# Per-state readiness counts in place of global drains of the layer-norm queues in the recurrent phase

A Trainium2 kernel in Tile, reviewed for correctness before it was run.

## The reference

~~~python
import numpy as np
import jax
import jax.numpy as jnp
def _softmax(x, axis=-1):
    return jax.nn.softmax(x, axis=axis)
def _gelu(x):
    return jax.nn.gelu(x, approximate=True)
def _silu(x):
    return jax.nn.silu(x)
def _sigmoid(x):
    return jax.nn.sigmoid(x)
def _layernorm(x, axis=-1, eps=1e-05):
    m = jnp.mean(x, axis=axis, keepdims=True)
    v = jnp.var(x, axis=axis, keepdims=True)
    return (x - m) / jnp.sqrt(v + eps)
def _scatter_add(tgt, idx, src, axis=0):
    return tgt.at[idx].add(src)
def _segment_sum(src, seg, n):
    return jax.ops.segment_sum(src, seg, n)
kernel_name = 'mk_pixart_resid_d1_seqx_r2_48d257'
def setup_inputs(seed: int=0):
    np.random.seed(seed)
    _w = jnp.asarray
    def _rec_inputs():
        import jax
        import jax.numpy as jnp
        _rk = jax.random.key(seed)
        x = 7.22e-05 + 1 * jax.random.normal(jax.random.fold_in(_rk, 1), (8, 512, 512), jnp.float32)
        _lenS = 512 - jax.random.randint(jax.random.fold_in(_rk, 7), (8,), 0, max(1, 512 // 4) + 1, jnp.int32)
        _lenS2 = 512 - jax.random.randint(jax.random.fold_in(_rk, 8), (8,), 0, max(1, 512 // 4) + 1, jnp.int32)
        _ctx_1024P = jax.random.normal(jax.random.fold_in(_rk, 11), (8, 16, 512), jnp.float32)
        _ctx_1024c = jax.random.dirichlet(jax.random.fold_in(_rk, 511), 0.3 * jnp.ones((16,), jnp.float32), (8, 512))
        _ctx_1024t = jnp.einsum('bsk,bkd->bsd', _ctx_1024c, _ctx_1024P)
        _ctx_1024t = _ctx_1024t * jax.lax.rsqrt(jnp.mean(jnp.square(_ctx_1024t)) + 1e-12) * 0.953939
        ctx_1024 = 5.54337e-07 + 0.0180436 * (_ctx_1024t + 0.3 * jax.random.normal(jax.random.fold_in(_rk, 611), (8, 512, 512), jnp.float32))
        cond_1024 = 0.000192168 + 0.0182672 * jax.random.normal(jax.random.fold_in(_rk, 12), (8, 512), jnp.float32)
        return (x, ctx_1024, cond_1024)
    x, ctx_1024, cond_1024 = _rec_inputs()
    def _L0_xcond_setup():
        import jax, jax.numpy as jnp
        import numpy as np
        B, S, H, L = (4, 1024, 512, 4)
        CLAMP_LO, CLAMP_HI = (1e-08, 1.0 - 1e-08)
        LN_EPS = 1e-05
        def _linear_scan(a, b):
            def combine(left, right):
                al, bl = left
                ar, br = right
                return (ar * al, ar * bl + br)
            _, h = jax.lax.associative_scan(combine, (a, b), axis=1)
            return h
        def _mingru(x, Wz, bz, Wh, bh):
            z = jax.nn.sigmoid(jnp.einsum('bsi,hi->bsh', x, Wz) + bz)
            h_tilde = jnp.tanh(jnp.einsum('bsi,hi->bsh', x, Wh) + bh)
            a = jnp.clip(1.0 - z, CLAMP_LO, CLAMP_HI)
            return _linear_scan(a, z * h_tilde)
        def _layernorm(x, gamma, beta):
            mu = jnp.mean(x, axis=-1, keepdims=True)
            var = jnp.mean(jnp.square(x - mu), axis=-1, keepdims=True)
            return (x - mu) * jax.lax.rsqrt(var + LN_EPS) * gamma + beta
        def _stack(x, Wz, bz, Wh, bh, gamma, beta):
            h = x
            for i in range(L):
                h_new = _mingru(h, Wz[i], bz[i], Wh[i], bh[i])
                if i > 0:
                    h_new = h_new + h
                h = _layernorm(h_new, gamma, beta)
            return h
        key = jax.random.key(seed)
        ks = jax.random.split(key, 13)
        s = 1.0 / np.sqrt(H)
        u = lambda k, shape: jax.random.uniform(k, shape, jnp.float32, -s, s)
        return {'x': jax.random.normal(ks[0], (B, S, H), jnp.float32), 'fwd_Wz': u(ks[1], (L, H, H)), 'fwd_bz': u(ks[2], (L, H)), 'fwd_Wh': u(ks[3], (L, H, H)), 'fwd_bh': u(ks[4], (L, H)), 'bwd_Wz': u(ks[5], (L, H, H)), 'bwd_bz': u(ks[6], (L, H)), 'bwd_Wh': u(ks[7], (L, H, H)), 'bwd_bh': u(ks[8], (L, H)), 'fusion_W': u(ks[9], (H, 2 * H)), 'fusion_b': u(ks[10], (H,)), 'ln_gamma': jnp.ones((H,), jnp.float32), 'ln_beta': jnp.zeros((H,), jnp.float32)}
    _L0_xcond_all = _L0_xcond_setup()
    _L0_xcond_in = {k: v for k, v in _L0_xcond_all.items() if k in ('fusion_W', 'fusion_b', 'ln_gamma', 'ln_beta')}
    del _L0_xcond_all
    def _L0_ffn_setup():
        import jax, jax.numpy as jnp
        import numpy as np
        EPS = 1e-06
        LN_EPS = 1e-05
        def _absmean_core(W):
            gamma = jnp.mean(jnp.abs(W)) + EPS
            Ws = W / gamma
            Wq = jnp.sign(Ws) * jnp.minimum(jnp.round(jnp.abs(Ws)), 1.0)
            return (Wq, gamma)
        @jax.custom_vjp
        def absmean(W):
            return _absmean_core(W)[0]
        def _absmean_fwd(W):
            Wq, gamma = _absmean_core(W)
            return (Wq, gamma)
        def _absmean_bwd(gamma, g):
            return (g / gamma,)
        absmean.defvjp(_absmean_fwd, _absmean_bwd)
        def layernorm(x, w, b, eps=LN_EPS):
            mu = jnp.mean(x, axis=-1, keepdims=True)
            var = jnp.mean((x - mu) ** 2, axis=-1, keepdims=True)
            return (x - mu) * jax.lax.rsqrt(var + eps) * w + b
        key = jax.random.key(seed)
        k1, k2, k3 = jax.random.split(key, 3)
        d, h = (512, 2048)
        B, T = (8, 1024)
        return {'x': jax.random.normal(k1, (B, T, d), jnp.float32), 'W_fc': jax.random.normal(k2, (h, d), jnp.float32), 'ln_w': jnp.ones((h,), jnp.float32), 'ln_b': jnp.zeros((h,), jnp.float32), 'W_proj': jax.random.normal(k3, (d, h), jnp.float32)}
    _L0_ffn_all = _L0_ffn_setup()
    _L0_ffn_in = {k: v for k, v in _L0_ffn_all.items() if k in ('W_fc', 'ln_w', 'ln_b', 'W_proj')}
    del _L0_ffn_all
    return {'x': x, 'ctx_1024': ctx_1024, 'cond_1024': cond_1024, 'L0_xcond_fusion_W': _L0_xcond_in['fusion_W'], 'L0_xcond_fusion_b': _L0_xcond_in['fusion_b'], 'L0_xcond_ln_gamma': _L0_xcond_in['ln_gamma'], 'L0_xcond_ln_beta': _L0_xcond_in['ln_beta'], 'L0_ffn_W_fc': _L0_ffn_in['W_fc'], 'L0_ffn_ln_w': _L0_ffn_in['ln_w'], 'L0_ffn_ln_b': _L0_ffn_in['ln_b'], 'L0_ffn_W_proj': _L0_ffn_in['W_proj']}
def reference(x, ctx_1024, cond_1024, L0_xcond_fusion_W, L0_xcond_fusion_b, L0_xcond_ln_gamma, L0_xcond_ln_beta, L0_ffn_W_fc, L0_ffn_ln_w, L0_ffn_ln_b, L0_ffn_W_proj):
    import jax
    import jax.numpy as jnp
    def _L0_xcond_ref(x, fwd_Wz, fwd_bz, fwd_Wh, fwd_bh, bwd_Wz, bwd_bz, bwd_Wh, bwd_bh, fusion_W, fusion_b, ln_gamma, ln_beta):
        import jax, jax.numpy as jnp
        import numpy as np
        B, S, H, L = (4, 1024, 512, 4)
        CLAMP_LO, CLAMP_HI = (1e-08, 1.0 - 1e-08)
        LN_EPS = 1e-05
        def _linear_scan(a, b):
            def combine(left, right):
                al, bl = left
                ar, br = right
                return (ar * al, ar * bl + br)
            _, h = jax.lax.associative_scan(combine, (a, b), axis=1)
            return h
        def _mingru(x, Wz, bz, Wh, bh):
            z = jax.nn.sigmoid(jnp.einsum('bsi,hi->bsh', x, Wz) + bz)
            h_tilde = jnp.tanh(jnp.einsum('bsi,hi->bsh', x, Wh) + bh)
            a = jnp.clip(1.0 - z, CLAMP_LO, CLAMP_HI)
            return _linear_scan(a, z * h_tilde)
        def _layernorm(x, gamma, beta):
            mu = jnp.mean(x, axis=-1, keepdims=True)
            var = jnp.mean(jnp.square(x - mu), axis=-1, keepdims=True)
            return (x - mu) * jax.lax.rsqrt(var + LN_EPS) * gamma + beta
        def _stack(x, Wz, bz, Wh, bh, gamma, beta):
            h = x
            for i in range(L):
                h_new = _mingru(h, Wz[i], bz[i], Wh[i], bh[i])
                if i > 0:
                    h_new = h_new + h
                h = _layernorm(h_new, gamma, beta)
            return h
        h_fwd = _stack(x, fwd_Wz, fwd_bz, fwd_Wh, fwd_bh, ln_gamma, ln_beta)
        h_bwd = _stack(jnp.flip(x, axis=1), bwd_Wz, bwd_bz, bwd_Wh, bwd_bh, ln_gamma, ln_beta)
        h_bwd = jnp.flip(h_bwd, axis=1)
        h_comb = jnp.concatenate([h_fwd, h_bwd], axis=-1)
        return jnp.einsum('bsi,hi->bsh', h_comb, fusion_W) + fusion_b
    def _L0_ffn_ref(x, W_fc, ln_w, ln_b, W_proj):
        import jax, jax.numpy as jnp
        import numpy as np
        EPS = 1e-06
        LN_EPS = 1e-05
        def _absmean_core(W):
            gamma = jnp.mean(jnp.abs(W)) + EPS
            Ws = W / gamma
            Wq = jnp.sign(Ws) * jnp.minimum(jnp.round(jnp.abs(Ws)), 1.0)
            return (Wq, gamma)
        @jax.custom_vjp
        def absmean(W):
            return _absmean_core(W)[0]
        def _absmean_fwd(W):
            Wq, gamma = _absmean_core(W)
            return (Wq, gamma)
        def _absmean_bwd(gamma, g):
            return (g / gamma,)
        absmean.defvjp(_absmean_fwd, _absmean_bwd)
        def layernorm(x, w, b, eps=LN_EPS):
            mu = jnp.mean(x, axis=-1, keepdims=True)
            var = jnp.mean((x - mu) ** 2, axis=-1, keepdims=True)
            return (x - mu) * jax.lax.rsqrt(var + eps) * w + b
        h = jnp.einsum('btd,hd->bth', x, absmean(W_fc))
        h = jax.nn.gelu(h, approximate=False)
        h = layernorm(h, ln_w, ln_b)
        return jnp.einsum('bth,dh->btd', h, absmean(W_proj))
    x = x + _L0_xcond_ref(_layernorm(x, axis=-1), ctx_1024, cond_1024, ctx_1024, cond_1024, ctx_1024, cond_1024, ctx_1024, cond_1024, L0_xcond_fusion_W, L0_xcond_fusion_b, L0_xcond_ln_gamma, L0_xcond_ln_beta)
    x = x + _L0_ffn_ref(_layernorm(x, axis=-1), L0_ffn_W_fc, L0_ffn_ln_w, L0_ffn_ln_b, L0_ffn_W_proj)
    return x
_drawn_inputs = setup_inputs
def setup_inputs(seed=0):
    import zlib
    import numpy as np
    out = dict(_drawn_inputs(seed))
    spreads = {'L0_xcond_ln_gamma': (1.0, 0.2),
     'L0_xcond_ln_beta': (0.0, 0.1),
     'L0_ffn_ln_w': (1.0, 0.2),
     'L0_ffn_ln_b': (0.0, 0.1)}
    factors = {}
    for name, (base, spread) in spreads.items():
        noise = np.random.default_rng([zlib.crc32(name.encode()), seed]).standard_normal(out[name].shape)
        drawn = base * np.exp(spread * noise) if base else spread * noise
        out[name] = jnp.asarray(drawn.astype(out[name].dtype))
    for name, factor in factors.items():
        out[name] = (out[name] * factor).astype(out[name].dtype)
    return out
~~~

## The kernel before

This version passed the check below.

~~~python
from contextlib import ExitStack
import concourse.bass as bass
import concourse.tile as tile
from concourse import mybir
from concourse.bass import ts
from concourse.masks import make_identity
from concourse._compat import with_exitstack
F32 = mybir.dt.float32
F32R = mybir.dt.float32r
AF = mybir.ActivationFunctionType
ALU = mybir.AluOpType
AX = mybir.AxisListType
PSUM = bass.MemoryType.PSUM
P = 128
LN_EPS = 1e-5
Q_EPS = 1e-6
CLAMP_LO = 1e-8
CLAMP_HI = 1.0 - 1e-8
@with_exitstack
def kernel_body(
    ctx: ExitStack,
    tc: tile.TileContext,
    x: bass.AP,
    gru_wT: bass.AP,
    gru_b: bass.AP,
    fus_wT: bass.AP,
    fus_b: bass.AP,
    gamma: bass.AP,
    beta: bass.AP,
    fc_wT: bass.AP,
    ffn_ln_w: bass.AP,
    ffn_ln_b: bass.AP,
    proj_wT: bass.AP,
    out: bass.AP,
):
    nc = tc.nc
    B, S, H = x.shape
    L = gru_wT.shape[0]
    F = fc_wT.shape[1]
    NC_ = H // P
    NT = S // P
    NF = F // P
    NQ = F // 512
    NP_ = NF // NC_
    const = ctx.enter_context(tc.tile_pool(name="const", bufs=1))
    small = ctx.enter_context(tc.tile_pool(name="small", bufs=8))
    wpool = ctx.enter_context(tc.tile_pool(name="wts", bufs=1))
    hp = ctx.enter_context(tc.tile_pool(name="h", bufs=6))
    dram = ctx.enter_context(tc.tile_pool(name="x1", bufs=1, space=bass.MemoryType.DRAM))
    rec = ExitStack()
    ctx.push(rec)
    fusp = rec.enter_context(tc.tile_pool(name="fus", bufs=1))
    tokp = rec.enter_context(tc.tile_pool(name="tok", bufs=11))
    xsp = rec.enter_context(tc.tile_pool(name="xs", bufs=9))
    stgp = rec.enter_context(tc.tile_pool(name="stg", bufs=4))
    x1 = [[dram.tile([P, H], F32, tag=f"x1_{b}_{t}", name=f"x1_{b}_{t}") for t in range(NT)] for b in range(B)]
    gw = [wpool.tile([P, NC_, H], F32, tag=f"w{l}", name=f"gw{l}") for l in range(L)]
    xs = {}
    def load_x(use, b, t):
        xs[use, b, t] = xsp.tile([P, H], F32, tag="xs", name=f"x{use}_{b}_{t}")
        nc.sync.dma_start(out=xs[use, b, t], in_=x[b, ts(t, P), :])
    def load_gw(l):
        nc.scalar.dma_start(out=gw[l], in_=gru_wT[l].rearrange("(c p) h -> p c h", p=P))
    gb = const.tile([P, L, NC_], F32, name="gb")
    gam = const.tile([P, NC_], F32, name="gam")
    bet = const.tile([P, NC_], F32, name="bet")
    fb = const.tile([P, H], F32, name="fb")
    lnw = const.tile([P, NF], F32, name="lnw")
    lnb = const.tile([P, NF], F32, name="lnb")
    for t in range(NT):
        load_x("n", 0, t)
    load_gw(0)
    nc.scalar.dma_start(out=gb, in_=gru_b)
    nc.scalar.dma_start(out=gam, in_=gamma)
    nc.scalar.dma_start(out=bet, in_=beta)
    for t in range(NT):
        load_x("n", 1, t)
    fw = fusp.tile([P, 2 * NC_, H], F32, name="fw")
    nc.scalar.dma_start(out=fb, in_=fus_b.broadcast_to([P, H]))
    nc.scalar.dma_start(out=fw, in_=fus_wT.rearrange("(c p) h -> p c h", p=P))
    for l in range(1, L):
        load_gw(l)
    nc.scalar.dma_start(out=lnw, in_=ffn_ln_w)
    nc.scalar.dma_start(out=lnb, in_=ffn_ln_b)
    ident = const.tile([P, P], F32, name="ident")
    make_identity(nc, ident)
    ones = const.tile([P, P], F32, name="ones")
    nc.vector.memset(ones, 1.0)
    mhalf = const.tile([P, 1], F32, name="mhalf")
    nc.vector.memset(mhalf, -0.5)
    ngb = const.tile([P, L, NC_], F32, name="ngb")
    def stats(parts, name, rs=None):
        st = small.tile([P, NQ, 6], F32, tag="st", name=f"st_{name}")
        for i, p in enumerate(parts):
            nc.vector.bn_stats(st[:, i, :], p)
        mv = small.tile([P, 2], F32, tag="mv", name=f"mv_{name}")
        nc.vector.bn_aggr(mv, st[:, : len(parts), :].rearrange("p n s -> p (n s)"))
        ve = small.tile([P, 1], F32, tag="ve", name=f"ve_{name}")
        nc.vector.tensor_scalar(ve, mv[:, 1:2], LN_EPS, None, ALU.add)
        if rs is None:
            rs = small.tile([P, 1], F32, tag="rs", name=f"rs_{name}")
        nc.gpsimd.tensor_tensor(rs, ve, mhalf, ALU.pow)
        return mv[:, 0:1], rs
    def normalise(dst, src, mu_rs):
        nc.vector.tensor_scalar(dst, src, mu_rs[0], mu_rs[1], ALU.subtract, ALU.mult)
    def ternary(dst, w, hi_lo):
        nc.vector.tensor_scalar(dst, w, hi_lo[1], None, ALU.is_lt)
        nc.vector.scalar_tensor_tensor(dst, w, hi_lo[0], dst.bitcast(F32), ALU.is_gt, ALU.subtract)
    def fc_part(i):
        return fc_wT[ts(i % NC_, P), ts(i // NC_, 512)]
    def proj_part(i):
        return proj_wT[ts(i, P), :]
    NW = NQ * NC_
    fcq, pwq = [], []
    with rec, tc.manual_schedule():
        zp = rec.enter_context(tc.tile_pool(name="z", bufs=14))
        gp = rec.enter_context(tc.tile_pool(name="gate", bufs=3))
        ps_u = rec.enter_context(tc.tile_pool(name="ps_u", bufs=3, space=PSUM))
        ps_t = rec.enter_context(tc.tile_pool(name="ps_t", bufs=3, space=PSUM))
        ps_f = rec.enter_context(tc.tile_pool(name="ps_f", bufs=2, space=PSUM))
        nc.vector.tensor_scalar(ngb, gb, -1.0, None, ALU.mult)
        now = [0]
        state = {}
        xT = {}
        rsv = {}
        turns, backs = [], []
        class Tokens(list):
            def append(self, tile_):
                super().append(tile_)
                self.at = now[0] + 2
        def ready(at):
            if isinstance(at, Tokens):
                return len(at) == NT and at.at <= now[0]
            return at <= now[0]
        def shares(cap_t, cap_b):
            mid, last = [], []
            for q, cap in ((turns, cap_t), (backs, cap_b)):
                for _ in range(cap):
                    if not q or not ready(q[0][0]):
                        break
                    m, e = q.pop(0)[1]()
                    if m is not None:
                        mid.append(m)
                    last.append(e)
            return mid, last
        def tokens(source, tok, rs, name):
            def go():
                src = source()
                mu, r = stats([src], name, rs)
                if tok is None:
                    return None, lambda: None
                nmr = small.tile([P, 1], F32, tag="nmr", name=f"nmr_{name}")
                def mid():
                    nc.vector.scalar_tensor_tensor(nmr, mu, -1.0, r, ALU.mult, ALU.mult)
                def last():
                    tile_ = tokp.tile([P, H], F32, tag="tok", name=f"tok_{name}")
                    nc.scalar.activation(tile_, src, AF.Identity, bias=nmr, scale=r)
                    tok.append(tile_)
                return mid, last
            return go
        def turned(zs, t, name):
            def source():
                pt = ps_t.tile([P, H], F32, tag="pt", name=f"pt_{name}")
                for c in range(NC_):
                    nc.tensor.transpose(pt[:, ts(c, P)], zs[c][:, ts(t, P)], ident)
                return pt
            return source
        def back(toks, dst, c, affine, name):
            def go():
                pf = ps_f.tile([P, S], F32, tag="pf", name=f"pf_{name}")
                for t in range(NT):
                    nc.tensor.transpose(pf[:, ts(t, P)], toks[t][:, ts(c, P)], ident)
                def last():
                    if affine:
                        nc.scalar.activation(
                            dst()[:, c, :], pf, AF.Identity,
                            bias=bet[:, c : c + 1], scale=gam[:, c : c + 1],
                        )
                    else:
                        nc.scalar.copy(dst()[:, c, :], pf)
                return None, last
            return go
        def norm(s, zs, tag):
            toks, at = Tokens(), now[0]
            def dst():
                if s not in state:
                    state[s] = hp.tile([P, NC_, S], F32, tag="h", name=f"h_{s[0]}{s[1]}")
                return state[s]
            for t in range(NT):
                turns.append([at + 1, tokens(turned(zs, t, f"{tag}_{t}"), toks, None, f"{tag}_{t}")])
            for c in range(NC_):
                backs.append([toks, back(toks, dst, c, True, f"{tag}_{c}")])
        def norm_last(s, tag):
            rsv[s] = small.tile([P, NT], F32, tag="rsv", name=f"rsv_{tag}")
            zs = [state[s][:, c, :] for c in range(NC_)]
            for t in range(NT):
                turns.append([now[0] + 1, tokens(turned(zs, t, f"{tag}_{t}"), None, rsv[s][:, t : t + 1], f"{tag}_{t}")])
        def norm_x(b, at, gap):
            toks = Tokens()
            def dst():
                if b not in xT:
                    xT[b] = hp.tile([P, NC_, S], F32, tag="h", name=f"xT_{b}")
                return xT[b]
            for t in range(NT):
                xturns.append([at + gap * t, tokens(lambda t=t: xs["n", b, t], toks, None, f"x{b}_{t}")])
            for c in range(NC_):
                xbacks.append([toks, back(toks, dst, c, False, f"x{b}_{c}")])
        xturns, xbacks = [], []
        def x_shares():
            mid, last = [], []
            for q in (xturns, xbacks):
                if q and ready(q[0][0]):
                    m, e = q.pop(0)[1]()
                    if m is not None:
                        mid.append(m)
                    last.append(e)
            return mid, last
        extra = []
        def slot(work=None, cap_t=1, cap_b=1):
            end = work() if work is not None else None
            mid, last = shares(cap_t, cap_b)
            m, e = x_shares()
            if end is not None:
                end(mid + m)
            else:
                for f in mid + m:
                    f()
            for f in last + e:
                f()
            if extra and extra[0][0] <= now[0]:
                extra.pop(0)[1]()
            now[0] += 1
        def gates(h, l, o, name, scans):
            def work():
                u = ps_u.tile([P, S], F32, tag="u", name=f"u_{name}")
                for c in range(NC_):
                    nc.tensor.matmul(
                        u, lhsT=gw[l][:, c, ts(o, P)], rhs=h[:, c, :],
                        start=(c == 0), stop=(c == NC_ - 1),
                    )
                z = zp.tile([P, S], F32, tag="z", name=f"z_{name}")
                t = gp.tile([P, S], F32, tag="t", name=f"t_{name}")
                a = gp.tile([P, S], F32, tag="a", name=f"a_{name}")
                nc.scalar.activation(a, u, AF.Sigmoid, bias=ngb[:, l, o : o + 1], scale=-1.0)
                nc.scalar.activation(z, u, AF.Sigmoid, bias=gb[:, l, o : o + 1])
                nc.scalar.activation(t, u, AF.Tanh, bias=gb[:, l, o : o + 1])
                def end(mid):
                    nc.vector.tensor_scalar(a, a, CLAMP_HI, CLAMP_LO, ALU.min, ALU.max)
                    nc.vector.tensor_tensor(z, z, t, ALU.mult)
                    for f in mid:
                        f()
                    scans(a, z)
                return end
            return work
        def scan(dst, a, z, backward):
            d = slice(None, None, -1) if backward else slice(None)
            nc.vector.tensor_tensor_scan(dst[:, d], a[:, d], z[:, d], 0.0, ALU.mult, ALU.add)
        def first_layer(b):
            zf, zb = [], []
            h = xT[b]
            for o in range(NC_):
                def scans(a, z, o=o):
                    f = zp.tile([P, S], F32, tag="z", name=f"zf_{b}_{o}")
                    scan(f, a, z, False)
                    scan(z, a, z, True)
                    zf.append(f)
                    zb.append(z)
                slot(gates(h, 0, o, f"{b}_0_{o}", scans))
            state[b, 0] = xT.pop(b)
            now[0] -= 1
            norm((b, 0), zf, f"{b}0_0")
            norm((b, 1), zb, f"{b}1_0")
            now[0] += 1
        def layer(s, l):
            zs = []
            h = state[s]
            for o in range(NC_):
                def scans(a, z, o=o):
                    scan(z, a, z, s[1] == 1)
                    zs.append(z)
                    if l < L - 1:
                        nc.vector.tensor_tensor(z, z, h[:, o, :], ALU.add)
                    elif o == NC_ - 1:
                        for c in range(NC_):
                            nc.vector.tensor_tensor(h[:, c, :], zs[c], h[:, c, :], ALU.add)
                slot(gates(h, l, o, f"{s[0]}{s[1]}_{l}_{o}", scans))
            now[0] -= 1
            if l < L - 1:
                norm(s, zs, f"{s[0]}{s[1]}_{l}")
            else:
                norm_last(s, f"{s[0]}{s[1]}_{l}")
            now[0] += 1
        def fusion(b):
            hs = [state.pop((b, 0)), state.pop((b, 1))]
            rs = [rsv.pop((b, 0)), rsv.pop((b, 1))]
            for t in range(NT):
                def work(t=t):
                    xt = xs["f", b, t]
                    nc.vector.tensor_tensor(xt, xt, fb, ALU.add)
                    pus = []
                    for d in range(2):
                        pu = ps_u.tile([P, H], F32, tag="u", name=f"pu_{b}_{t}_{d}")
                        for c in range(NC_):
                            nc.tensor.matmul(
                                pu, lhsT=hs[d][:, c, ts(t, P)], rhs=fw[:, d * NC_ + c, :],
                                start=(c == 0), stop=(c == NC_ - 1),
                            )
                        pus.append(pu)
                    def end(mid):
                        for f in mid:
                            f()
                        for d in range(2):
                            nc.vector.scalar_tensor_tensor(
                                xt, pus[d], rs[d][:, t : t + 1], xt, ALU.mult, ALU.add
                            )
                        nc.sync.dma_start(out=x1[b][t], in_=xt)
                    return end
                slot(work, 2, 2)
        def settle(*keys):
            while any(k not in state for k in keys) or turns or backs:
                slot(None, 2, 2)
        sums = {n: const.tile([P, NW], F32, name=f"sums_{n}") for n in ("fc", "pw")}
        limits = {}
        def staged(part, i, name):
            w = stgp.tile([P, 512], F32, tag="stg", name=f"{name}_{i}")
            nc.sync.dma_start(out=w, in_=part(i))
            return w
        def absolute(part, i, name):
            w = staged(part, i, f"{name}a")
            nc.scalar.activation(w, w, AF.Abs, accum_out=sums[name][:, i : i + 1])
        def threshold(name):
            tot = const.tile([P, 1], F32, name=f"tot_{name}")
            nc.vector.tensor_reduce(tot, sums[name], AX.X, ALU.add)
            pth = ps_u.tile([P, 512], F32, tag="u", name=f"pth_{name}")
            nc.tensor.matmul(pth[:, 0:1], lhsT=ones, rhs=tot, start=True, stop=True)
            absmean = const.tile([P, 1], F32, name=f"absmean_{name}")
            nc.vector.tensor_scalar(absmean, pth[:, 0:1], 1.0 / (H * F), Q_EPS, ALU.mult, ALU.add)
            hi = const.tile([P, 1], F32, name=f"hi_{name}")
            nc.vector.tensor_scalar(hi, absmean, 0.5, None, ALU.mult)
            lo = const.tile([P, 1], F32, name=f"lo_{name}")
            nc.vector.tensor_scalar(lo, absmean, -0.5, None, ALU.mult)
            limits[name] = (hi, lo)
        def quantised(made, part, i, name, new):
            if i % NC_ == 0:
                made.append(new(i // NC_))
            w = staged(part, i, f"{name}b")
            ternary(made[-1][:, i % NC_, :], w, limits[name])
        def new_fc(i):
            return wpool.tile([P, NC_, 512], F32R, tag=f"w{i}", name=f"fcq{i}")
        def new_pw(i):
            return hp.tile([P, NP_, 512], F32R, tag="h", name=f"pwq{i}")
        def fold_fusion():
            pb = ps_u.tile([P, H], F32, tag="u", name="pb")
            for k in range(2 * NC_):
                c = k % NC_
                nc.tensor.matmul(
                    pb, lhsT=bet[:, c : c + 1].broadcast_to([P, P]), rhs=fw[:, k, :],
                    start=(k == 0), stop=(k == 2 * NC_ - 1),
                )
            nc.vector.tensor_tensor(fb, pb, fb, ALU.add)
            for k in range(2 * NC_):
                c = k % NC_
                nc.vector.tensor_scalar(fw[:, k, :], fw[:, k, :], gam[:, c : c + 1], None, ALU.mult)
            for d in range(2):
                pm = ps_u.tile([P, H], F32, tag="u", name=f"pm_{d}")
                for c in range(NC_):
                    nc.tensor.matmul(
                        pm, lhsT=ones, rhs=fw[:, d * NC_ + c, :], start=(c == 0), stop=(c == NC_ - 1),
                    )
                for c in range(NC_):
                    w = fw[:, d * NC_ + c, :]
                    nc.vector.scalar_tensor_tensor(w, pm, -1.0 / H, w, ALU.mult, ALU.add)
        def load_pair(use, b):
            for t in range(NT):
                load_x(use, b, t)
        norm_x(0, 0, 0)
        norm_x(1, 0, 0)
        while len(xbacks) > NC_:
            slot()
        first_layer(0)
        while xbacks:
            slot()
        first_layer(1)
        fold_fusion()
        settle((0, 0), (0, 1), (1, 0), (1, 1))
        for b in range(0, B, 2):
            last_pair = b + 2 == B
            if b == 0:
                for name, part in (("fc", fc_part), ("pw", proj_part)):
                    for i in range(NW):
                        extra.append([0, lambda n=name, p=part, i=i: absolute(p, i, n)])
                    extra.append([0, lambda n=name: threshold(n)])
            if last_pair:
                at = now[0]
                for i in range(NW):
                    extra.append([at + 16 * (i // NC_), lambda i=i: quantised(fcq, fc_part, i, "fc", new_fc)])
                for i in range(2 * NC_):
                    extra.insert((i // NC_ + 1) * 2 * NC_ - NC_ + i % NC_, [at, lambda i=i: quantised(pwq, proj_part, i, "pw", new_pw)])
            for l in range(1, L):
                for s in ((b, 0), (b, 1), (b + 1, 0), (b + 1, 1)):
                    if l == L - 1 and not last_pair and s[1] == 0:
                        norm_x(s[0] + 2, now[0], 1)
                    if l == L - 2 and not last_pair and s[1] == 1:
                        load_pair("n", s[0] + 2)
                    layer(s, l)
            load_pair("f", b)
            if not last_pair:
                first_layer(b + 2)
            else:
                settle()
            load_pair("f", b + 1)
            fusion(b)
            if not last_pair:
                first_layer(b + 3)
            fusion(b + 1)
        while extra:
            extra.pop(0)[1]()
        for i in range(2 * NC_, NW):
            quantised(pwq, proj_part, i, "pw", new_pw)
    xpool = ctx.enter_context(tc.tile_pool(name="xres", bufs=3))
    pwp = ctx.enter_context(tc.tile_pool(name="rows", bufs=1))
    xres = {}
    tokp = ctx.enter_context(tc.tile_pool(name="ytok", bufs=4))
    ypool = ctx.enter_context(tc.tile_pool(name="y", bufs=2))
    gpool = ctx.enter_context(tc.tile_pool(name="g", bufs=2))
    accp = ctx.enter_context(tc.tile_pool(name="acc", bufs=1))
    ps_h = ctx.enter_context(tc.tile_pool(name="ps_h", bufs=2, space=PSUM))
    ps_x = ctx.enter_context(tc.tile_pool(name="ps_x", bufs=2, space=PSUM))
    ps_o = ctx.enter_context(tc.tile_pool(name="ps_o", bufs=1, space=PSUM))
    parts = []
    for v, name in ((lnw, "lnw"), (lnb, "lnb")):
        hi = const.tile([P, NF], F32R, name=f"{name}_hi")
        lo = const.tile([P, NF], F32R, name=f"{name}_lo")
        nc.vector.tensor_copy(hi, v)
        nc.vector.tensor_tensor(lo, v, hi.bitcast(F32), ALU.subtract)
        parts.append((hi, lo))
    def block_in(b):
        xres[b] = xpool.tile([P, NT, H], F32, tag="x1", name=f"xr{b}")
        for t in range(NT):
            nc.sync.dma_start(out=xres[b][:, t, :], in_=x1[b][t])
        srcs = [xres[b][:, t, :] for t in range(NT)]
        found = [stats([s], f"y{b}_{t}") for t, s in enumerate(srcs)]
        toks = []
        for t in range(NT):
            tok = tokp.tile([P, H], F32, tag="tok", name=f"ytok_{b}_{t}")
            normalise(tok, srcs[t], found[t])
            toks.append(tok)
        hi = ypool.tile([P, NC_, S], F32R, tag="yhi", name=f"yhi_{b}")
        lo = ypool.tile([P, NC_, S], F32R, tag="ylo", name=f"ylo_{b}")
        for c in range(NC_):
            px = ps_x.tile([P, S], F32, tag="px", name=f"py_{b}_{c}")
            for t in range(NT):
                nc.tensor.transpose(px[:, ts(t, P)], toks[t][:, ts(c, P)], ident)
            nc.scalar.copy(hi[:, c, :], px)
            nc.vector.tensor_tensor(lo[:, c, :], px, hi.bitcast(F32)[:, c, :], ALU.subtract)
        return hi, lo
    ys = {0: block_in(0), 1: block_in(1)}
    rows = []
    for (hi, lo), name in zip(parts, ("c1", "c2")):
        pc = ps_x.tile([P, H], F32, tag="px", name=f"p_{name}")
        for k in range(NF):
            for i, part in enumerate((hi, lo)):
                nc.tensor.matmul(
                    pc, lhsT=part[:, k : k + 1].broadcast_to([P, P]), rhs=pwq[k // NP_][:, k % NP_, :],
                    start=(k == 0 and i == 0), stop=(k == NF - 1 and i == 1),
                )
        row = pwp.tile([P, H], F32, tag=name, name=name)
        nc.scalar.copy(row, pc)
        rows.append(row)
    c1, c2 = rows
    def ffn(b):
        yhi, ylo = ys.pop(b)
        for t in range(NT):
            xt = xres[b][:, t, :]
            nc.gpsimd.tensor_tensor(xt, xt, c2, ALU.add)
        po = [ps_o.tile([P, H], F32, tag=f"po{t}", name=f"po_{b}_{t}") for t in range(NT)]
        acc = accp.tile([P, S], F32, tag="acc", name=f"acc_{b}")
        acc2 = accp.tile([P, S], F32, tag="acc2", name=f"acc2_{b}")
        def fc(k):
            ph = ps_h.tile([P, S], F32, tag="ph", name=f"ph_{b}_{k}")
            for c in range(NC_):
                w = fcq[k // NP_][:, c, ts(k % NP_, P)]
                nc.tensor.matmul(ph, lhsT=w, rhs=yhi[:, c, :], start=(c == 0), stop=False)
                nc.tensor.matmul(ph, lhsT=w, rhs=ylo[:, c, :], start=False, stop=(c == NC_ - 1))
            g = gpool.tile([P, S], F32, tag="g", name=f"g_{b}_{k}")
            nc.scalar.activation(g, ph, AF.Gelu)
            ghi = gpool.tile([P, S], F32R, tag="ghi", name=f"ghi_{b}_{k}")
            nc.scalar.activation(ghi, g, AF.Copy, scale=lnw[:, k : k + 1])
            sq = gpool.tile([P, S], F32, tag="sq", name=f"sq_{b}_{k}")
            nc.scalar.activation(sq, g, AF.Square)
            glo = gpool.tile([P, S], F32R, tag="glo", name=f"glo_{b}_{k}")
            nc.vector.scalar_tensor_tensor(
                glo, g, lnw[:, k : k + 1], ghi.bitcast(F32), ALU.mult, ALU.subtract
            )
            return g, sq, ghi, glo
        prev = None
        for k in range(NF + 1):
            cur = fc(k) if k < NF else None
            if prev is not None:
                g, sq, ghi, glo = prev
                kp = k - 1
                for t in range(NT):
                    for i, part in enumerate((ghi, glo)):
                        nc.tensor.matmul(
                            po[t], lhsT=part[:, ts(t, P)], rhs=pwq[kp // NP_][:, kp % NP_, :],
                            start=(kp == 0 and i == 0), stop=(kp == NF - 1 and i == 1),
                        )
                if kp == 0:
                    first = (g, sq)
                elif kp == 1:
                    nc.vector.tensor_tensor(acc, first[0], g, ALU.add)
                    nc.vector.tensor_tensor(acc2, first[1], sq, ALU.add)
                else:
                    nc.vector.tensor_tensor(acc, acc, g, ALU.add)
                    nc.vector.tensor_tensor(acc2, acc2, sq, ALU.add)
            prev = cur
        pst = ps_x.tile([P, 512], F32, tag="px", name=f"pst_{b}")
        for t in range(NT):
            for i, v in enumerate((acc, acc2)):
                nc.tensor.matmul(
                    pst[:, 2 * t + i : 2 * t + i + 1], lhsT=v[:, ts(t, P)], rhs=ones[:, 0:1],
                    start=True, stop=True,
                )
        sums = small.tile([P, NT, 2], F32, tag="sums", name=f"sums_{b}")
        nc.vector.tensor_scalar(
            sums, pst[:, 0 : 2 * NT].rearrange("p (t i) -> p t i", i=2), 1.0 / F, None, ALU.mult
        )
        nmu = small.tile([P, NT], F32, tag="nmu", name=f"nmu_{b}")
        nc.vector.tensor_scalar(nmu, sums[:, :, 0], -1.0, None, ALU.mult)
        var = small.tile([P, NT], F32, tag="var", name=f"var_{b}")
        nc.vector.tensor_tensor(var, nmu, sums[:, :, 0], ALU.mult)
        nc.vector.tensor_tensor(var, var, sums[:, :, 1], ALU.add)
        nc.vector.tensor_scalar(var, var, 0.0, LN_EPS, ALU.max, ALU.add)
        rsg = small.tile([P, NT], F32, tag="rsg", name=f"rsg_{b}")
        nc.gpsimd.tensor_tensor(rsg, var, mhalf.broadcast_to([P, NT]), ALU.pow)
        for t in range(NT):
            xt = xres[b][:, t, :]
            cen = gpool.tile([P, H], F32, tag="sq", name=f"cen_{b}_{t}")
            nc.vector.scalar_tensor_tensor(cen, c1, nmu[:, t : t + 1], po[t], ALU.mult, ALU.add)
            nc.vector.scalar_tensor_tensor(xt, cen, rsg[:, t : t + 1], xt, ALU.mult, ALU.add)
            nc.sync.dma_start(out=out[b, ts(t, P), :], in_=xt)
    for b in range(B):
        ffn(b)
        if b + 2 < B:
            ys[b + 2] = block_in(b + 2)
def kernel(**inputs):
    import numpy as _np
    import concourse.bacc as _bacc
    import concourse.tile as _tile
    from concourse.bass_utils import run_bass_kernel_spmd as _run
    L = 4
    def cols(v):
        return v.reshape(-1, P).T
    x = _np.asarray(inputs["x"])
    cond = _np.asarray(inputs["cond_1024"])[:L]
    laid = {
        "x": x,
        "gru_wT": _np.asarray(inputs["ctx_1024"])[:L].transpose(0, 2, 1),
        "gru_b": cond.reshape(L, -1, P).transpose(2, 0, 1),
        "fus_wT": _np.asarray(inputs["L0_xcond_fusion_W"]).T,
        "fus_b": _np.asarray(inputs["L0_xcond_fusion_b"]).reshape(1, -1),
        "gamma": cols(_np.asarray(inputs["L0_xcond_ln_gamma"])),
        "beta": cols(_np.asarray(inputs["L0_xcond_ln_beta"])),
        "fc_wT": _np.asarray(inputs["L0_ffn_W_fc"]).T,
        "ffn_ln_w": cols(_np.asarray(inputs["L0_ffn_ln_w"])),
        "ffn_ln_b": cols(_np.asarray(inputs["L0_ffn_ln_b"])),
        "proj_wT": _np.asarray(inputs["L0_ffn_W_proj"]).T,
    }
    nc = _bacc.Bacc("TRN2", target_bir_lowering=False, num_devices=1)
    arrays, args = {}, []
    for name, a in laid.items():
        a = _np.ascontiguousarray(a)
        arrays[f"in_{name}_dram"] = a
        args.append(
            nc.dram_tensor(f"in_{name}_dram", a.shape, mybir.dt.from_np(a.dtype), kind="ExternalInput").ap()
        )
    args.append(nc.dram_tensor("out_0_dram", x.shape, F32, kind="ExternalOutput").ap())
    with _tile.TileContext(nc) as tc:
        kernel_body(tc, *args)
    r = _run(nc, [arrays], core_ids=[0])
    return r.results[0]["out_0_dram"]
~~~

## The change

The recurrent phase interleaves layer-norm work (turns into token layout, and backs into channel layout) with gate and fusion slots. The change counts the queued items of each state or input block in `left`. `first_layer`, `layer` and `fusion` then call `need(...)`, which runs empty slots only until the items of their own keys have been issued. This replaces the `settle` drains and the two start-up loops, so a layer can start while other states' norms are still queued and the engines lose fewer slots.

~~~diff
--- before.py
+++ after.py
@@ -137,13 +137,24 @@
             for q, cap in ((turns, cap_t), (backs, cap_b)):
                 for _ in range(cap):
                     if not q or not ready(q[0][0]):
                         break
-                    m, e = q.pop(0)[1]()
-                    if m is not None:
-                        mid.append(m)
-                    last.append(e)
+                    take(q, mid, last)
             return mid, last
+        left = {}
+        def queue(q, key, at, go):
+            left[key] = left.get(key, 0) + 1
+            q.append((at, key, go))
+        def take(q, mid, last):
+            _, key, go = q.pop(0)
+            left[key] -= 1
+            m, e = go()
+            if m is not None:
+                mid.append(m)
+            last.append(e)
+        def need(*keys):
+            while any(left.get(k) for k in keys):
+                slot(None, 2, 2)
         def tokens(source, tok, rs, name):
             def go():
                 src = source()
                 mu, r = stats([src], name, rs)
@@ -186,35 +197,32 @@
                 if s not in state:
                     state[s] = hp.tile([P, NC_, S], F32, tag="h", name=f"h_{s[0]}{s[1]}")
                 return state[s]
             for t in range(NT):
-                turns.append([at + 1, tokens(turned(zs, t, f"{tag}_{t}"), toks, None, f"{tag}_{t}")])
+                queue(turns, s, at + 1, tokens(turned(zs, t, f"{tag}_{t}"), toks, None, f"{tag}_{t}"))
             for c in range(NC_):
-                backs.append([toks, back(toks, dst, c, True, f"{tag}_{c}")])
+                queue(backs, s, toks, back(toks, dst, c, True, f"{tag}_{c}"))
         def norm_last(s, tag):
             rsv[s] = small.tile([P, NT], F32, tag="rsv", name=f"rsv_{tag}")
             zs = [state[s][:, c, :] for c in range(NC_)]
             for t in range(NT):
-                turns.append([now[0] + 1, tokens(turned(zs, t, f"{tag}_{t}"), None, rsv[s][:, t : t + 1], f"{tag}_{t}")])
+                queue(turns, s, now[0] + 1, tokens(turned(zs, t, f"{tag}_{t}"), None, rsv[s][:, t : t + 1], f"{tag}_{t}"))
         def norm_x(b, at, gap):
             toks = Tokens()
             def dst():
                 if b not in xT:
                     xT[b] = hp.tile([P, NC_, S], F32, tag="h", name=f"xT_{b}")
                 return xT[b]
             for t in range(NT):
-                xturns.append([at + gap * t, tokens(lambda t=t: xs["n", b, t], toks, None, f"x{b}_{t}")])
+                queue(xturns, b, at + gap * t, tokens(lambda t=t: xs["n", b, t], toks, None, f"x{b}_{t}"))
             for c in range(NC_):
-                xbacks.append([toks, back(toks, dst, c, False, f"x{b}_{c}")])
+                queue(xbacks, b, toks, back(toks, dst, c, False, f"x{b}_{c}"))
         xturns, xbacks = [], []
         def x_shares():
             mid, last = [], []
             for q in (xturns, xbacks):
                 if q and ready(q[0][0]):
-                    m, e = q.pop(0)[1]()
-                    if m is not None:
-                        mid.append(m)
-                    last.append(e)
+                    take(q, mid, last)
             return mid, last
         extra = []
         def slot(work=None, cap_t=1, cap_b=1):
             end = work() if work is not None else None
@@ -255,8 +263,9 @@
         def scan(dst, a, z, backward):
             d = slice(None, None, -1) if backward else slice(None)
             nc.vector.tensor_tensor_scan(dst[:, d], a[:, d], z[:, d], 0.0, ALU.mult, ALU.add)
         def first_layer(b):
+            need(b)
             zf, zb = [], []
             h = xT[b]
             for o in range(NC_):
                 def scans(a, z, o=o):
@@ -271,8 +280,9 @@
             norm((b, 0), zf, f"{b}0_0")
             norm((b, 1), zb, f"{b}1_0")
             now[0] += 1
         def layer(s, l):
+            need(s)
             zs = []
             h = state[s]
             for o in range(NC_):
                 def scans(a, z, o=o):
@@ -290,8 +300,9 @@
             else:
                 norm_last(s, f"{s[0]}{s[1]}_{l}")
             now[0] += 1
         def fusion(b):
+            need((b, 0), (b, 1))
             hs = [state.pop((b, 0)), state.pop((b, 1))]
             rs = [rsv.pop((b, 0)), rsv.pop((b, 1))]
             for t in range(NT):
                 def work(t=t):
@@ -315,11 +326,8 @@
                             )
                         nc.sync.dma_start(out=x1[b][t], in_=xt)
                     return end
                 slot(work, 2, 2)
-        def settle(*keys):
-            while any(k not in state for k in keys) or turns or backs:
-                slot(None, 2, 2)
         sums = {n: const.tile([P, NW], F32, name=f"sums_{n}") for n in ("fc", "pw")}
         limits = {}
         def staged(part, i, name):
             w = stgp.tile([P, 512], F32, tag="stg", name=f"{name}_{i}")
@@ -374,16 +382,11 @@
             for t in range(NT):
                 load_x(use, b, t)
         norm_x(0, 0, 0)
         norm_x(1, 0, 0)
-        while len(xbacks) > NC_:
-            slot()
         first_layer(0)
-        while xbacks:
-            slot()
         first_layer(1)
         fold_fusion()
-        settle((0, 0), (0, 1), (1, 0), (1, 1))
         for b in range(0, B, 2):
             last_pair = b + 2 == B
             if b == 0:
                 for name, part in (("fc", fc_part), ("pw", proj_part)):
@@ -405,10 +408,8 @@
                     layer(s, l)
             load_pair("f", b)
             if not last_pair:
                 first_layer(b + 2)
-            else:
-                settle()
             load_pair("f", b + 1)
             fusion(b)
             if not last_pair:
                 first_layer(b + 3)
~~~

## The check

The check is the build for the chip, then a run in the instruction-level simulator with its race detector on. The run must end, and the outputs must be finite and agree with the reference within bounds. The ways it can end:

A. it passes
B. a data race: two accesses to the same memory (SBUF, PSUM or DRAM) that nothing orders, a PSUM bank conflict among them
C. a semaphore race: a wait that different increments can meet, or an increment or clear that is not ordered with a wait and can change what the wait sees
D. deadlock or hang: instructions wait on each other for ever, whether the build finds the cycle, the simulator stops, or the run times out
E. NaN or inf turns up in an output or on the way
F. wrong values: finite, but they differ from the reference by more than the check allows
G. a read of memory that was never written or still holds another tile's data, or an access out of bounds
H. the build refuses the kernel: no space, an operand or instruction that the hardware rules do not allow, or a check of the builder such as low-precision accumulation
I. the chip stops the program with an error

## The review, before the run

Notation: B=8, NT=NC_=4, and slot numbers are `now[0]`.

**Bookkeeping: safe.**
- Integer keys (x blocks) and tuple keys (states) cannot collide.
- `take` lowers `left` inside a slot, but the `last` closures run before that slot ends. `need` is only called between slots, so `state[s]`, `xT[b]` and `rsv` exist and are written when it returns.
- Both queues are FIFO with reachable times, so `need` terminates. The final fusions drain all remaining turns.

**Start-up.**
- `need(0)` runs slots 0–8, `first_layer(0)` 9–12 and `first_layer(1)` 13–16, as before.
- Then `need((0, 0))` runs only slots 17–19. Six turns remain: (1,0) 2–3 and (1,1) 0–3.
- A layer has four slots with `cap_t=1` and queues four turns, so this two-slot backlog never shrinks. The old `settle` started layer 1 with empty queues.
- Later `need` calls find zero. For example, the layer-2 backs of (0,0) run in 48–51 and `layer((0,0),3)` starts at 52.

**z tiles (14), `hp` (6), `small`: safe.** The lagged steady state holds about 10 z tiles. The 15 z tiles at slot 16 also occurred before. `hp` holds four states plus two xT.

**Weights in the last pair: safe.** `fcq` takes over the `gw` slots at `at + 16 * (i // NC_)`. That would break if `need` added slots there, but the cap-2 fusion slots clear the backlog first.

**Token tiles: the place that deserves least trust.** `tokp` has `bufs=11`. A token tile is freed only after all four backs of its state have read it. Around layer 3 of the first pair (slots 52 on):
- (0,1): turns 46–49, backs 52–55.
- (1,0): turns 50–53, backs 56–59.
- (1,1): turns 54–57, backs from 60.
- x block 2: `norm_x(s[0] + 2, now[0], 1)` makes tokens in 52–55, backs 57–60.

In slot 54 the second new token is the 12th. It waits for the (0,1) back of slot 55. PE can reach that back because ACT evacuates the slot-54 `pf` before it stalls. After slot 55 there are 4+2+4=10 live, and after slot 56 there are 11.

In slot 57 the `last` of turn (1,1) 3 writes the 12th token. The earliest release is now the (1,0) back 3 of slot 59, two slots on. `for f in last + e` puts this token write on ACT ahead of that slot's two `pf` evacuations, for (1,0) back 1 and x back 0. Both banks of `ps_f` (`bufs=2`) are therefore full.

PE reaches (1,0) back 2 in slot 58 and needs a `pf` bank. Neither is freed until ACT passes the token write, which waits for PE to finish back 3 behind it. This is a cycle: ACT waits on a `tok` slot, PE waits on a `pf` bank.

The old order also reached 12 tokens, in the fourth slot of layer 3. There the missing release was one slot ahead, and the blocked x token came after that slot's `pf` evacuation, so PE could get through. The old margin was exactly that.

This holds if `tc.manual_schedule()` keeps each engine in written order, as the slot design implies. If ACT could move the evacuations ahead of the blocked token, the kernel would survive.

**PSUM and numerics: safe.** The bank total is 3+3+2=8. No matmul flags, dtypes or formulas change. Tile derives the semaphores, and no access loses its dependency.

Chances: A 14%, B 1%, C 1%, D 79%, E 1%, F 1%, G 1%, H 2%, I 0%.

Forecast: D.

## The result

The version deadlocked.

~~~text
DeadlockException: Deadlock detected!
Tile xf_1_1_2841 (needed by I-2842, InstDMACopy from kernel.py::61) is waiting for a slot of tag 'xs' of pool 'xs' (bufs=9); all of that tag's slots are held by xf_0_0_2713, xf_0_1_2715, xf_0_2_2717, xf_0_3_2719, xf_1_0_2839, xn_3_0_1859, xn_3_1_1861, xn_3_2_1863, xn_3_3_1865.
Tile tok_11_2_3_2312 (needed by I-2313, InstActivation from kernel.py::168) is waiting for a slot of tag 'tok' of pool 'tok' (bufs=11); all of that tag's slots are held by tok_10_2_0_1984, tok_10_2_1_2032, tok_10_2_2_2079, tok_10_2_3_2128, tok_11_2_0_2177, tok_11_2_1_2230, tok_11_2_2_2270, tok_x2_0_2082, tok_x2_1_2131, tok_x2_2_2180, tok_x2_3_2233.
Tile pf_10_2_2_2340 (needed by I-2341, InstMatmult from kernel.py::183) is waiting for a slot of tag 'pf' of pool 'ps_f' (bufs=2); all of that tag's slots are held by pf_10_2_1_2298, pf_x2_0_2303.
If the tiles on a line above must be live at the same time, raise bufs= for their tag or give some of them another tag.
  line 579, in kernel: with _tile.TileContext(nc) as tc:
~~~

## The repair

A later version passed the same check. Against the failing version:

~~~diff
--- before.py
+++ after.py
@@ -42,6 +42,7 @@
     NF = F // P
     NQ = F // 512
     NP_ = NF // NC_
+    TOK = 12
     const = ctx.enter_context(tc.tile_pool(name="const", bufs=1))
     small = ctx.enter_context(tc.tile_pool(name="small", bufs=8))
     wpool = ctx.enter_context(tc.tile_pool(name="wts", bufs=1))
@@ -50,7 +51,7 @@
     rec = ExitStack()
     ctx.push(rec)
     fusp = rec.enter_context(tc.tile_pool(name="fus", bufs=1))
-    tokp = rec.enter_context(tc.tile_pool(name="tok", bufs=11))
+    tokp = rec.enter_context(tc.tile_pool(name="tok", bufs=TOK))
     xsp = rec.enter_context(tc.tile_pool(name="xs", bufs=9))
     stgp = rec.enter_context(tc.tile_pool(name="stg", bufs=4))
     x1 = [[dram.tile([P, H], F32, tag=f"x1_{b}_{t}", name=f"x1_{b}_{t}") for t in range(NT)] for b in range(B)]
@@ -113,7 +114,7 @@
     NW = NQ * NC_
     fcq, pwq = [], []
     with rec, tc.manual_schedule():
-        zp = rec.enter_context(tc.tile_pool(name="z", bufs=14))
+        zp = rec.enter_context(tc.tile_pool(name="z", bufs=18))
         gp = rec.enter_context(tc.tile_pool(name="gate", bufs=3))
         ps_u = rec.enter_context(tc.tile_pool(name="ps_u", bufs=3, space=PSUM))
         ps_t = rec.enter_context(tc.tile_pool(name="ps_t", bufs=3, space=PSUM))
@@ -124,6 +125,7 @@
         xT = {}
         rsv = {}
         turns, backs = [], []
+        held = [0]
         class Tokens(list):
             def append(self, tile_):
                 super().append(tile_)
@@ -131,7 +133,7 @@
         def ready(at):
             if isinstance(at, Tokens):
                 return len(at) == NT and at.at <= now[0]
-            return at <= now[0]
+            return at <= now[0] and held[0] < TOK
         def shares(cap_t, cap_b):
             mid, last = [], []
             for q, cap in ((turns, cap_t), (backs, cap_b)):
@@ -161,6 +163,7 @@
                 if tok is None:
                     return None, lambda: None
                 nmr = small.tile([P, 1], F32, tag="nmr", name=f"nmr_{name}")
+                held[0] += 1
                 def mid():
                     nc.vector.scalar_tensor_tensor(nmr, mu, -1.0, r, ALU.mult, ALU.mult)
                 def last():
@@ -181,6 +184,8 @@
                 pf = ps_f.tile([P, S], F32, tag="pf", name=f"pf_{name}")
                 for t in range(NT):
                     nc.tensor.transpose(pf[:, ts(t, P)], toks[t][:, ts(c, P)], ident)
+                if c == NC_ - 1:
+                    held[0] -= NT
                 def last():
                     if affine:
                         nc.scalar.activation(
@@ -235,8 +240,8 @@
                     f()
             for f in last + e:
                 f()
-            if extra and extra[0][0] <= now[0]:
-                extra.pop(0)[1]()
+            if extra:
+                extra.pop(0)()
             now[0] += 1
         def gates(h, l, o, name, scans):
             def work():
@@ -381,6 +386,12 @@
         def load_pair(use, b):
             for t in range(NT):
                 load_x(use, b, t)
+        def freed(l):
+            for i in range(l * NC_, (l + 1) * NC_):
+                extra.append(lambda i=i: quantised(fcq, fc_part, i, "fc", new_fc))
+            if l < 2:
+                for i in range(l * NC_, (l + 1) * NC_):
+                    extra.append(lambda i=i: quantised(pwq, proj_part, i, "pw", new_pw))
         norm_x(0, 0, 0)
         norm_x(1, 0, 0)
         first_layer(0)
@@ -391,21 +402,19 @@
             if b == 0:
                 for name, part in (("fc", fc_part), ("pw", proj_part)):
                     for i in range(NW):
-                        extra.append([0, lambda n=name, p=part, i=i: absolute(p, i, n)])
-                    extra.append([0, lambda n=name: threshold(n)])
-            if last_pair:
-                at = now[0]
-                for i in range(NW):
-                    extra.append([at + 16 * (i // NC_), lambda i=i: quantised(fcq, fc_part, i, "fc", new_fc)])
-                for i in range(2 * NC_):
-                    extra.insert((i // NC_ + 1) * 2 * NC_ - NC_ + i % NC_, [at, lambda i=i: quantised(pwq, proj_part, i, "pw", new_pw)])
+                        extra.append(lambda n=name, p=part, i=i: absolute(p, i, n))
+                    extra.append(lambda n=name: threshold(n))
             for l in range(1, L):
+                if last_pair:
+                    freed(l - 1)
                 for s in ((b, 0), (b, 1), (b + 1, 0), (b + 1, 1)):
                     if l == L - 1 and not last_pair and s[1] == 0:
                         norm_x(s[0] + 2, now[0], 1)
                     if l == L - 2 and not last_pair and s[1] == 1:
                         load_pair("n", s[0] + 2)
                     layer(s, l)
+            if last_pair:
+                freed(L - 1)
             load_pair("f", b)
             if not last_pair:
                 first_layer(b + 2)
@@ -415,7 +424,7 @@
                 first_layer(b + 3)
             fusion(b + 1)
         while extra:
-            extra.pop(0)[1]()
+            extra.pop(0)()
         for i in range(2 * NC_, NW):
             quantised(pwq, proj_part, i, "pw", new_pw)
     xpool = ctx.enter_context(tc.tile_pool(name="xres", bufs=3))
~~~

## Which parts matter

Each of these was run through the same check:

- only the part of the repair at lines 45 to 53 (from `const = ctx.enter_context(tc.tile_pool(name="const", bufs=1))`) of the failing version: passed the check
- only the part of the repair at lines 116 to 127 (from `zp = rec.enter_context(tc.tile_pool(name="z", bufs=14))`) of the failing version: deadlocked, as before

## Why

**The fault.** The change removed `settle((0, 0), (0, 1), (1, 0), (1, 1))` before the layers. `need(s)` waits only until the queued items of the layer about to start have been issued. The shifted order needs 12 token tiles at once, and `tokp` has `bufs=11`.

**How the order shifts.** Counted from slot 0:
- `first_layer(1)` ends at slot 16.
- `need((0, 0))` runs slots 17–19 and leaves six turns queued.
- A layer has four slots, takes one turn per slot and queues four more, so the later turns of the first pair's layers come two slots late.

In the first pair, layer 2 of (1,0) has its turns in slots 50–53 and its backs in 56–59. Layer 2 of (1,1) has turns in 54–57 and backs from 60. `norm_x(s[0] + 2, now[0], 1)` puts the turns of x block 2 in slots 52–55 and its backs in 57–60.

**The cycle, in code order.** In slot 57 the backs allocate `pf_10_2_1` (tile 2298) and `pf_x2_0` (2303). Then `for f in last + e` issues the ScalarE work. First comes the write of `tok_11_2_3` (2312), then the copies that empty those two `pf` tiles. In slot 58 TensorE allocates `pf_10_2_2` (2340).

- ScalarE stops at `tok_11_2_3`. The 11 holders are the four `tok_10_2`, three `tok_11_2` and four `tok_x2`, as the message lists them. The earliest to be released are the `tok_10_2` tiles, read last by the (1,0) back 3 of slot 59. That reader stands after the waiter in code.
- TensorE stops at `pf_10_2_2`. Both slots are held by tiles whose evacuations stand earlier in code but behind the stalled ScalarE write.

ScalarE waits for a later TensorE instruction, and TensorE waits for ScalarE.

**Why the old order passed.** It also reached 12 tokens, in the fourth slot of layer 3. There the 12th was an x token, issued after that slot's `pf` evacuation, and the release came in the very next slot. TensorE could reach it.

**The `xs` line is a consequence.** `xf_1_1` is loaded after `first_layer(b + 2)`. Four of the nine holders, `xn_3_0` to `xn_3_3`, have readers earlier in code than that load: the x block 3 turns, in slots 60–63. Those lie past the stall. The `xf_0` tiles are read in `fusion(0)`, after the load. The passing part run leaves `xs` at nine.

**The repair.** The runs decide. The part with `TOK = 12` and `bufs=TOK` passed alone. It removes the wait itself:
- In this stretch the count in code order peaks at 12, in slots 54 and 57.
- Slot 58 writes no token, because the layer-3 turns go through `norm_last` with `tok` None.
- When x block 3 begins in slot 60, the (1,0) tokens are already free.

It cures the cycle rather than hiding it. For later pairs the evidence is the passing run, not a count.

`bufs=14` to 18 on the `z` pool, run together with the new line `held = [0]`, still deadlocked.

The `held[0] < TOK` test in `ready` makes the bound explicit. A turn is not issued while 12 tokens still await their fourth back. By the count above it would hold back one turn in slot 55, so it does alter the full repair's schedule. It is not needed for this check, and its effect without the larger pool is not run.

The rework of `extra` and `freed` concerns the weight loads. No tag of theirs appears in the message, and the passing part run does without it.

**Not settled.** No run shows whether reordering `last` so that evacuations precede token writes would be enough with 11 slots. Nor does any run show whether the other repair lines guard against a further fault.

## On a chip

The builder rejects this order, so no program reaches the chip. If the same order ran with the same waits it would hang, since ScalarE's queue is strict FIFO and TensorE's matmuls run in program order; the page "Debugging Trainium Hangs" lists an unsatisfiable set of waits as a usual cause. This rests on the skill pages and the code; no chip run is shown.

## The review in hindsight

The review was right in letter and mechanism, down to the tiles. The deciding step was to turn the removed drain into slot numbers ("this two-slot backlog never shrinks") and then list live tokens slot by slot around layer 3. That gave 11 after slot 56 and the 12th in slot 57.

It then placed the waiter among its neighbours: "`for f in last + e` puts this token write on ACT ahead of that slot's two `pf` evacuations". The message names exactly those tiles: `tok_11_2_3` waiting, `pf_10_2_1` and `pf_x2_0` holding.

Comparing with the old order was also sound. It showed why 12 tokens over 11 slots had been survivable before.

Its clearing of the 14 z tiles agrees with the runs as far as they go: enlarging only that pool left the deadlock, and the passing part run kept 14. It did not mention `xs`, but that line of the message is a consequence.

## What to carry to other kernels

When a full drain is replaced by a narrower wait, recount each pool at its new peak, because work left in the queues shifts later steps against one another. For every tile over the slot count, find the reader that is first to release a holder and ask whether its engine can get there while the waiting engine stands still. A second small pool, such as two PSUM banks emptied by the stalled engine, can close the cycle. A version that passed may already have been over its slot count and saved only by order.
